# A change to a kernel

A Trainium2 kernel in raw Bass. Each change is traced through the code before it is run; then its result is given, and at the end why.

## The inputs

From the reference program:

~~~python
kernel_name = 'mk_seq_preln_d2_jaxref_r8_991cf0'
~~~

The reference program's inputs, by name, type and shape:

~~~text
L0_attn_x: float32 [1, 2048, 128]
L0_attn_in_proj_w: float32 [128, 512]
L0_attn_conv_w: float32 [256, 1, 4]
L0_attn_conv_b: float32 [256]
L0_attn_x_proj_w: float32 [256, 33]
L0_attn_dt_w: float32 [1, 256]
L0_attn_dt_b: float32 [256]
L0_attn_A_log: float32 [256, 16]
L0_attn_D_param: float32 [256]
L0_attn_out_proj_w: float32 [256, 128]
L0_ffn_shared_w1: float32 [512, 128]
L0_ffn_shared_w2: float32 [128, 512]
L0_ffn_experts_w1: float32 [8, 512, 128]
L0_ffn_experts_w2: float32 [8, 128, 512]
L0_ffn_gate_w: float32 [8, 128]
L1_attn_Wq_w: float32 [128, 128]
L1_attn_Wq_b: float32 [128]
L1_attn_Wk_w: float32 [128, 128]
L1_attn_Wk_b: float32 [128]
L1_attn_Wv_w: float32 [128, 128]
L1_attn_Wv_b: float32 [128]
L1_attn_convq_w: float32 [128, 128, 3]
L1_attn_convq_b: float32 [128]
L1_attn_convk_w: float32 [128, 128, 3]
L1_attn_convk_b: float32 [128]
L1_attn_qproj_w: float32 [128, 256]
L1_attn_qproj_b: float32 [128]
L1_attn_kproj_w: float32 [128, 256]
L1_attn_kproj_b: float32 [128]
L1_attn_tau1_w: float32 [256, 1, 3]
L1_attn_tau1_b: float32 [256]
L1_attn_tau2_w: float32 [16, 256, 1]
L1_attn_tau2_b: float32 [16]
L1_attn_del1_w: float32 [256, 1, 3]
L1_attn_del1_b: float32 [256]
L1_attn_del2_w: float32 [16, 256, 1]
L1_attn_del2_b: float32 [16]
L1_attn_out_w: float32 [128, 128]
L1_attn_out_b: float32 [128]
L1_ffn_W1: float32 [8, 128, 512]
L1_ffn_b1: float32 [8, 512]
L1_ffn_W2: float32 [8, 512, 128]
L1_ffn_b2: float32 [8, 128]
~~~

## The kernel

This version passes the check below. Parts that the changes do not touch are left out, as marked.

~~~python
from contextlib import ExitStack
import concourse.bass as bass
import numpy as np
from concourse import mybir
ALU = mybir.AluOpType
ACT = mybir.ActivationFunctionType
AX = mybir.AxisListType
F32 = mybir.dt.float32
BF16 = mybir.dt.bfloat16
T = 2048
NB = T // 128
NH = 16
NG = 16
C = 512
# ... lines 15 to 23 left out
    def wait_ge(self, sem, value):
        if value > self.past.get(sem.name, 0):
            self.past[sem.name] = value
            self.e.wait_ge(sem, value)
# ... lines 28 to 37 left out
def pull(gen, n=1):
    for _ in range(n):
        if gen is not None and next(gen, 0) == 0:
            return None
    return gen
def drain(gen):
    for _ in gen or ():
        pass
def idle(n):
    for _ in range(n):
        yield
def scan_order(p):
# ... lines 50 to 54 left out
    for k in range(-2, NS + 1):
# ... lines 56 to 93 left out
        if 0 <= k - 1 < NS:
            p["sums"](k - 1)
        if k % 16 == 13:
            drain(pgen)
            pgen = None
    drain(sgen)
    p["collect"](3)
    lgen = chain(p["later"](), p["combine"]())
    for _ in chain(p["epilog"](3), both(p["gates"](3), p["ffn"](3))):
# ... lines 103 to 123 stand in the diff
    def take(self, n=1):
        self.used += n
# ... lines 126 to 135 stand in the diff
    def next_max():
        if unit["max"] < (NG - 1) * HALVES:
            G, j = 1 + unit["max"] // HALVES, unit["max"] % HALVES
# ... lines 139 to 152 stand in the diff
            p["pv"](G, h // 2, h % 2, done[t // 2])
    def after(G, h):
        q, last = G // 4, G % 4 == 3
# ... lines 156 to 159 left out
        elif h == 3:
            p["turn"](G, maxs.take())
        elif last and h == 5:
            p["heads"](q, maxs.take())
        elif last and h == 7:
            p["project"](q, maxs.take())
        elif last and h == 9:
            p["normed"](q)
        elif last and h == 11:
            p["flip"](q, maxs.take())
        elif last and h == 15:
# ... lines 171 to 177 stand in the diff
        if G < 4:
            p["weights"](2 * G)
            p["weights"](2 * G + 1)
        for h in range(HALVES):
            t = HALVES * G + h
            p["score"](G, h // 2, h % 2, exps.take(2))
            done[t // 2] = exps.used
            next_max()
            if unit["max"] % HALVES == 2 and 0 < unit["max"] < (NG - 1) * HALVES:
                p["finish"](unit["max"] // HALVES, maxs.take())
            elif t == (NG - 1) * HALVES - LEAD_MAXIMA + 1:
# ... lines 189 to 202 stand in the diff
        S = Signals(nc, ctx)
        def sb(name, shape, dt=F32, stack=ctx):
            return stack.enter_context(nc.sbuf_tensor(name, shape, dt))
        PS = ctx.enter_context(nc.psum_tensor("PS", [128, 8, 512], F32))
        def bank(i):
            return PS[:, i, :]
        x_tok = sb("x_tok", [128, NB, 128])
        xnT = sb("xnT", [128, T + 2])
        XN = xnT[:, 1:T + 1]
        ident = sb("ident", [128, 128])
# ... lines 213 to 225 left out
        with ExitStack() as ph:
            def sa(name, shape, dt=F32):
                return sb(name, shape, dt, ph)
# ... lines 229 to 240 left out
            f_w1 = sa("f_w1", [128, 9, 512])
            f_w2 = sa("f_w2", [128, 9, 4, 128])
# ... lines 243 to 249 left out
            bc = nc.dram_tensor("bc", [4, 32, C], F32, kind="Internal").ap()
            U = [sa(f"U{i}", [128, 2, C]) for i in range(3)]
            ZS = [sa(f"ZS{i}", [128, 2, C]) for i in range(3)]
            DL = [sa(f"DL{i}", [128, 2, C]) for i in range(2)]
            DU = [sa(f"DU{i}", [128, 2, C]) for i in range(2)]
            ab = [sa(f"ab{i}", [128, 2, C])[:, :, :] for i in range(3)]
            wb = [sa(f"wb{i}", [128, 2, C])[:, :, :] for i in range(3)]
            pb = [sa(f"pb{i}", [128, 2, C])[:, :, :] for i in range(2)]
# ... lines 258 to 264 stand in the diff
            tmp = sa("tmp", [128, 4, 8])
            rank = sa("rank", [128, 4, 8])
            G = sa("G", [128, 4, 8])
            mx = sa("mx", [128, 4, 4])
        with ExitStack() as ph:
            def sa(name, shape, dt=F32):
                return sb(name, shape, dt, ph)
# ... lines 272 to 276 left out
            aa = sa("aa", [128, 16416])
# ... lines 278 to 290 left out
            Gh = sa("Gh", [128, NB, 8])
            G2 = sa("G2", [128, 4, 8])
            gT = sa("gT", [8, 512])
# ... lines 294 to 301 left out
            nm = aa[0:4, 6656:7168]
            n1, n2 = aa[0:4, 7168:7680], aa[0:4, 7680:8192]
            n3 = aa[0:4, 8192:8960].bitcast(BF16).rearrange("p (k t) -> p k t", k=3)
            rs = aa[:, 8960:8976]
            mx4 = aa[:, 9024:9024 + 64].rearrange("p (b h c) -> p b h c", b=4, h=4)
            mxh = aa[:, 9088:9104].rearrange("p (b h) -> p b h", b=4)
            at = aa[:, 9216:9728].rearrange("p (b d) -> p b d", b=4)
            att = aa[:, 9728:10240]
            hw1 = [aa[:, 10240 + 512 * x:10752 + 512 * x] for x in range(8)]
# ... lines 311 to 316 stand in the diff
        def meet(e, w, name):
            e.drain().then_inc(S("end_" + name), 1)
            for other in ("pe", "act", "dve", "pool", "sp"):
# ... lines 320 to 325 left out
        def max_banks(m):
            return PS[:, 3 + 2 * (m % 2):5 + 2 * (m % 2), :]
        def first_banks(u):
            return PS[:, (0, 3, 5)[u % 3]:(2, 5, 7)[u % 3], :]
        def freed(m):
            return S(f"m_free{m % 2}"), m // 2 + 1
        def tensor_program(e):
# ... lines 333 to 337 left out
            def prolog(tc):
                ts = slice(512 * tc, 512 * tc + 512)
# ... lines 340 to 359 left out
                for g in range(2):
# ... lines 361 to 364 left out
                    e.matmul(bank(7), w_in[:, 256 + 128 * g:384 + 128 * g], XN[:, ts], start=True, stop=True).then_inc(
# ... lines 366 to 380 left out
            def sums(k):
                tc, n = divmod(k, 16)
                for g in range(2):
# ... lines 384 to 386 left out
                    e.matmul(bank(g), ident[:, :], wb[k % 3][:, g, :], start=(n == 0), stop=(n == 15)).then_inc(
                        S("mm_sum"), 1)
            def epilog(tc):
# ... lines 390 to 396 stand in the diff
                                     w_out[:, g, :], start=(g == 0), stop=(g == 1))
                t.then_inc(S("mm_out"), 1)
                yield from idle(4)
                yield from idle(4)
# ... lines 401 to 405 left out
                w.wait_ge(S("e_ln"), tc + 1)
                for b in range(4):
                    t = e.matmul(bank(6)[:, 8 * b:8 * b + 8], XN[:, 512 * tc + 128 * b:512 * tc + 128 * b + 128],
# ... lines 409 to 440 stand in the diff
                    w.wait_ge(S("p_xn"), 4 * (4 + tc) + 4)
                    w.wait_ge(S("p_ln"), 4 + tc)
                    w.wait_ge(S("p_pp"), 48)
                    transposes(7, xn1, S("p_tp"))
                    yield
            def combine():
                for i, (cn, pn) in enumerate((("convq", "qproj"), ("convk", "kproj"))):
# ... lines 448 to 453 left out
                    t.then_inc(S("mm_comb"), 1)
                    yield from idle(3)
                    w.wait_ge(S("c_evac"), i + 1)
# ... lines 457 to 463 stand in the diff
            transposes(0, xn3, S("p_tp"))
            evac = 0
            for i, wn in ((1, "Wk"), (0, "Wq")):
                for q in range(4):
# ... lines 468 to 470 left out
                    e.matmul(bank(2 + evac % 4), W[wn][:, :], XN[:, 512 * q:512 * q + 512], start=True,
# ... lines 472 to 508 left out
            def take_max(m):
                if m >= 2:
                    w.wait_ge(*freed(m - 2))
# ... lines 512 to 528 left out
                    else:
                        w.wait_ge(S("f_max"), u - 2)
                    max_pair(first_banks(u), 0, pair, b, c).then_inc(S("mm_first"), 1)
# ... lines 532 to 537 stand in the diff
                for b in range(4):
                    t = e.transpose(to[0:4, 0, 128 * b:128 * b + 128], mxh[:, b, :], ident[:, :])
                t.then_inc(S("m_full"), 1)
            def take_exp(s):
                if s >= 3:
                    w.wait_ge(S("e_free"), s - 2)
# ... lines 544 to 554 left out
            def pv(G, kb, n, exps):
                K = 16 * G + kb
                cs = slice(256 * n, 256 * n + 256)
                w.wait_ge(S("e_free"), exps)
# ... lines 559 to 567 left out
            def turn(G, m):
                to = take_max(m)
# ... lines 570 to 574 left out
            def heads(q, m):
                to = take_max(m)
# ... lines 577 to 581 left out
            def project(q, m):
                to = take_max(m)
# ... lines 584 to 587 left out
                t.then_inc(S("m_full"), 1)
            def flip(q, m):
                to = take_max(m)
# ... lines 591 to 593 left out
                t.then_inc(S("m_full"), 1)
                slot["flip", q] = m
            def gates(q, m):
                to = take_max(m)
                w.wait_ge(S("h_gate"), 4 * q + 4)
                for b in range(4):
                    t = e.transpose(to[0:8, 0, 128 * b:128 * b + 128], Gh[:, 4 * q + b, :], ident[:, :])
                t.then_inc(S("m_full"), 1)
                slot["gates"] = m
            def bias(q, m):
                to = take_max(m)
                w.wait_ge(*freed(slot["gates"]))
                w.wait_ge(S("d_bias"), W_BIAS)
                for b in range(4):
                    t = e.matmul(to[:, 0, 128 * b:128 * b + 128], gT[:, 128 * b:128 * b + 128], h_b2[:, :],
                                 start=True, stop=True)
                t.then_inc(S("m_full"), 1)
            def up(i, s):
                x, j = divmod(i, 4)
                q = x // 8
                to = take_exp(s)
                w.wait_ge(S("d_exp"), W_EXPERTS)
                w.wait_ge(*freed(slot["flip", q]))
# ... lines 617 to 634 stand in the diff
            e.activation(Am[:, :], w_al[:, :, :].rearrange("p g n -> p (g n)"), ACT.Exp).then_inc(S("Am"), 1)
            w.wait_ge(S("Am"), 1)
            e.mul(Am[:, :], Am[:, :], -1.0).then_inc(S("Am"), 1)
            def prolog(tc):
                Ux, Zx = U[tc % 3], ZS[tc % 3]
                yield from idle(4)
                w.wait_ge(S("p_tp"), tc + 1)
                e.activation(XN[:, 512 * tc:512 * tc + 512], bank(7), ACT.Copy).then_inc(S("p_ln"), 1)
# ... lines 643 to 648 left out
                for g in range(2):
                    w.wait_ge(S("p_mm_z"), 2 * tc + g + 1)
                    w.wait_ge(S("yz"), 2 * (tc - 2))
                    e.activation(Zx[:, g, :], bank(7), ACT.Tanh, scale=0.5).then_inc(S("p_thz"), 1)
# ... lines 653 to 657 left out
                e.activation(row[0:33, :], bank(7)[0:33, :], ACT.Copy).then_inc(S("p_row"), 1)
                yield
                for g in range(2):
# ... lines 661 to 665 left out
                    e.activation(yy, bank(7), ACT.Abs, bias=w_db[:, g:g + 1]).then_inc(S("p_spa"), 1)
                    w.wait_ge(S("p_spa"), i + 1)
                    e.activation(yy, yy, ACT.Exp, scale=-1.0).then_inc(S("p_spe"), 1)
                    yield
                    for r in range(5):
# ... lines 671 to 674 left out
                        e.activation(bank(7), yy, ACT.Square, bias=cst[:, r:r + 1]).then_inc(S("p_sq"), 1)
                        yield from idle(2)
                    yield
            def rows(k):
                tc, n = divmod(k, 16)
                for g in range(2):
# ... lines 681 to 684 left out
                    e.activation(ab[k % 3][:, g, :], DL[tc % 2][:, g, :], ACT.Exp, scale=Am[:, c:c + 1]).then_inc(
                        S("a"), 1)
            def epilog(tc):
                yield from idle(9)
                w.wait_ge(S("e_tp"), tc + 1)
                w.wait_ge(S("p_mm_x"), 2 * min(tc + 2, 4))
                e.activation(XN[:, 512 * tc:512 * tc + 512], bank(6), ACT.Copy).then_inc(S("e_ln"), 1)
                yield from idle(3)
            def gates(tc):
# ... lines 694 to 705 stand in the diff
                for tc in range(3):
                    yield from idle(4)
                    w.wait_ge(S("p_tp"), 4 + tc + 1)
                    e.activation(XN[:, 512 * tc:512 * tc + 512], bank(7), ACT.Copy).then_inc(S("p_ln"), 1)
                    yield
            def combine():
                for i, cn in enumerate(("convq", "convk")):
                    yield
                    w.wait_ge(S("mm_comb"), i + 1)
                    e.activation(W[cn][:, :, :].rearrange("p j n -> p (j n)"), bank(7)[:, 0:384], ACT.Copy).then_inc(
# ... lines 716 to 720 left out
            e.activation(XN[:, 1536:2048], bank(0), ACT.Copy).then_inc(S("p_ln"), 1)
            def template(slot):
                w.wait_ge(S("tmpl"), 7)
                e.activation(QP[:, slot, :, :], tmpl[:, :].unsqueeze(2).to_broadcast([128, 8, 512]),
                             ACT.Copy).then_inc(S("q_tmpl"), 1)
            template(0)
            template(1)
            for evac in range(8):
# ... lines 729 to 731 left out
                e.activation(PD[i][:, 1 + 512 * q:513 + 512 * q], bank(2 + q), ACT.Identity,
                             bias=cols[:, i:i + 1]).then_inc(S("proj"), 1)
            def conv(i):
                for q in range(4):
                    w.wait_ge(S("mm_conv"), 4 * (1 - i) + q + 1)
                    e.activation(C3[i][:, 512 * q:512 * q + 512], bank(2 + q), ACT.Identity,
                                 bias=cols[:, 4 + i:5 + i]).then_inc(S("conv"), 1)
            def gate(i):
                out_, bcol, M = ((tauR, cols[:, 6:7], 128), (delT, cols[0:16, 7:8], 16))[i]
                for q in range(4):
                    w.wait_ge(S("mm_gates"), 4 * i + q + 1)
                    e.activation(out_[:, 512 * q:512 * q + 512], bank(2 + q)[0:M, :], ACT.Sigmoid,
                                 bias=bcol).then_inc(S("gate"), 1)
# ... lines 745 to 751 left out
            def finish(G, m):
                w.wait_ge(S("m_full"), m + 1)
# ... lines 754 to 757 left out
                e.activation(nm, max_banks(m)[0:4, 0, :], ACT.Copy).then_inc(freed(m)[0], 1)
            def score(G, kb, n, s):
                K = 16 * G + kb
                for hh in range(2):
# ... lines 762 to 764 left out
                    else:
                        w.wait_ge(S("pv"), 2 * (K - 2))
                    c = 512 * (2 * n + hh)
                    e.activation(Pt[K % 3][:, c:c + 512], bank((s + hh) % 3), ACT.Exp).then_inc(S("e_free"), 1)
            def heads(q, m):
                w.wait_ge(S("m_full"), m + 1)
                e.activation(att, max_banks(m)[:, 0, :], ACT.Copy).then_inc(freed(m)[0], 1)
            def flip(q, m):
                w.wait_ge(S("m_full"), m + 1)
# ... lines 774 to 795 stand in the diff
            e.memset(xnT[:, T + 1:T + 2], 0.0).then_inc(S("edge"), 1)
            w.wait_ge(S("d_scan"), W_SCAN)
            e.scalar_tensor_tensor(out=w_cv[:, :, :], in0=w_cv[:, :, :], scalar=0.5,
                                   in1=w_in[:, 0:256].unsqueeze(1).to_broadcast([128, 4, 256]), op0=ALU.mult,
                                   op1=ALU.mult).then_inc(S("half_w"), 1)
            e.tensor_scalar(w_cb[:, :], w_cb[:, :], 0.5, None, ALU.mult).then_inc(S("half_w"), 1)
            w.wait_ge(S("const"), 11)
            e.tensor_copy(bank(2), starts[:, :]).then_inc(S("starts"), 1)
            def norm(i, tc, xn, st, pre):
                for b in range(4):
                    e.bn_stats(st6[:, st + b, :], x_tok[:, 4 * tc + b, :]).then_inc(S(pre + "_st"), 1)
# ... lines 807 to 811 left out
                e.tensor_scalar(rstd[:, st:st + 4], mv[:, st:st + 4, 1], 1e-5, None, ALU.add).then_inc(
# ... lines 813 to 817 left out
                for b in range(4):
                    e.tensor_scalar(xn[:, b, :], x_tok[:, 4 * tc + b, :], mv[:, st + b, 0:1],
                                    rstd[:, st + b:st + b + 1], ALU.subtract, ALU.mult).then_inc(S(pre + "_xn"), 1)
                yield from idle(2)
            def prolog(tc):
# ... lines 823 to 887 left out
            def epilog(tc):
# ... lines 889 to 895 left out
                xs = x_tok[:, 4 * tc:4 * tc + 4, :].rearrange("p b d -> p (b d)")
                w.wait_ge(S("mm_out"), tc + 1)
                e.tensor_tensor(xs, xs, bank(6), ALU.add).then_inc(S("x_res"), 1)
# ... lines 899 to 903 left out
                e.tensor_copy(lg[:, :, :].rearrange("p b x -> p (b x)"), bank(6)[:, 0:32]).then_inc(S("logit"), 1)
                yield
            def gates(tc):
                n = 18 * tc
                def bc(v):
                    return v.unsqueeze(2).to_broadcast([128, 4, 8])
                def first_max(n, mv_, onehot):
                    e.tensor_reduce(mv_, lg[:, :, :], AX.X, ALU.max).then_inc(S("gt"), 1)
                    w.wait_ge(S("gt"), n + 1)
                    e.tensor_tensor(tmp[:, :, :], lg[:, :, :], bc(mv_), ALU.is_equal).then_inc(S("gt"), 1)
                    yield
                    w.wait_ge(S("gt"), n + 2)
                    w.wait_ge(S("tables"), 8)
                    e.tensor_tensor(tmp[:, :, :], tmp[:, :, :], rank[:, :, :], ALU.mult).then_inc(S("gt"), 1)
                    w.wait_ge(S("gt"), n + 3)
                    e.tensor_reduce(mx[:, 2, :], tmp[:, :, :], AX.X, ALU.max).then_inc(S("gt"), 1)
                    yield
                    w.wait_ge(S("gt"), n + 4)
                    e.tensor_tensor(onehot, tmp[:, :, :], bc(mx[:, 2, :]), ALU.is_equal).then_inc(S("gt"), 1)
                w.wait_ge(S("logit"), tc + 1)
                yield from first_max(n, mx[:, 0, :], oh[:, :, :])
                w.wait_ge(S("gt"), n + 5)
# ... lines 926 to 932 stand in the diff
                yield from idle(2)
                w.wait_ge(S("g_exp"), tc + 1)
                e.tensor_scalar(mx[:, 3, :], mx[:, 2, :], 2.0, 2.0, ALU.mult, ALU.add).then_inc(S("gt"), 1)
                w.wait_ge(S("gt"), n + 13)
                e.reciprocal(mx[:, 3, :], mx[:, 3, :]).then_inc(S("gt"), 1)
                w.wait_ge(S("gt"), n + 14)
                e.tensor_tensor(mx[:, 2, :], mx[:, 2, :], mx[:, 3, :], ALU.mult).then_inc(S("gt"), 1)
                yield
                e.tensor_tensor(oh[:, :, :], oh[:, :, :], bc(mx[:, 3, :]), ALU.mult).then_inc(S("gt"), 1)
                w.wait_ge(S("gt"), n + 15)
# ... lines 943 to 982 stand in the diff
                for i, (cn, pn) in enumerate((("convq", "qproj"), ("convk", "kproj"))):
                    yield from idle(2)
                    w.wait_ge(S("c_evac"), i + 1)
                    e.tensor_tensor(W[cn][:, 1, :], W[cn][:, 1, :], W[pn][:, 0, :], ALU.add).then_inc(S("c_w"), 1)
                    yield from idle(2)
                    w.wait_ge(S("mm_cbias"), i + 1)
                    e.tensor_tensor(cols[:, 4 + i:5 + i], cols[:, 4 + i:5 + i], bank(7)[:, 0:1], ALU.add).then_inc(
                        S("c_bias"), 1)
                    yield
            scan_order(IDLE | dict(prolog=prolog, clamp=clamp, scanP=scanP, mulW=mulW, scanX=scanX, collect=collect,
                                   epilog=epilog, gates=gates, ffn=ffn, later=later, combine=combine))
            meet(e, w, "dve")
            drain(norm(7, 3, xn3, 0, "p"))
            for i in range(2):
                for g in range(2):
# ... lines 998 to 1001 left out
                    e.tensor_scalar(c, xnT[:, 0:T], t1w[:, i, g, 0:1], t1w[:, i, g, 3:4], ALU.mult, ALU.add).then_inc(
                        S("t1"), 1)
                    for j in (1, 2):
                        w.wait_ge(S("t1"), n + j)
                        e.scalar_tensor_tensor(out=c, in0=xnT[:, j:j + T], scalar=t1w[:, i, g, j:j + 1], in1=c,
                                               op0=ALU.mult, op1=ALU.add).then_inc(S("t1"), 1)
# ... lines 1008 to 1056 left out
            def finish(G, m):
# ... lines 1058 to 1084 left out
            def project(q, m):
                xs = x_tok[:, 4 * q:4 * q + 4, :]
# ... lines 1087 to 1094 left out
            def normed(q):
                drain(slot["norm"])
            def flip(q, m):
# ... lines 1098 to 1102 left out
                def count(dst, src, m, n):
# ... lines 1104 to 1107 left out
                    e.tensor_reduce(dst, c16[:, :, 0:m], AX.X, ALU.add).then_inc(S("h_cnt"), 1)
                count(a_, s_, 16, n + 1)
                w.wait_ge(S("h_cnt"), n + 3)
                e.tensor_scalar(s_, s_, -1.0, None, ALU.mult).then_inc(S("h_cnt"), 1)
# ... lines 1112 to 1115 left out
                e.tensor_scalar(a_, tr, 16.0, 0.125, ALU.add, ALU.mult).then_inc(S("h_cnt"), 1)
                count(b_, a_, 4, n + 8)
                w.wait_ge(S("h_cnt"), n + 10)
                e.scalar_tensor_tensor(out=tr, in0=b_, scalar=-8.0, in1=tr, op0=ALU.mult, op1=ALU.add).then_inc(
                    S("h_cnt"), 1)
                w.wait_ge(S("h_cnt"), n + 11)
                e.tensor_scalar(tr, tr, 16.0, None, ALU.add).then_inc(S("h_cnt"), 1)
# ... lines 1123 to 1125 left out
                e.tensor_tensor(Gq, eA[:, 0, :, :], hb_, ALU.is_equal).then_inc(S("h_gate"), 1)
                e.tensor_tensor(G2[:, :, :], eA[:, 1, :, :], hb_, ALU.is_equal).then_inc(S("h_gate"), 1)
                w.wait_ge(S("h_gate"), 4 * q + 2)
                e.tensor_tensor(Gq, Gq, G2[:, :, :], ALU.add).then_inc(S("h_gate"), 1)
                w.wait_ge(S("h_gate"), 4 * q + 3)
                e.tensor_scalar(Gq, Gq, 0.5, None, ALU.mult).then_inc(S("h_gate"), 1)
            def bias(q, m):
                xs = x_tok[:, 4 * q:4 * q + 4, :].rearrange("p b d -> p (b d)")
# ... lines 1134 to 1153 stand in the diff
            w.wait_ge(S("const"), 1)
            e.affine_select(out=ident[:, :], in_=ident[:, :], compare_op=ALU.not_equal, fill=1.0, base=0,
# ... lines 1156 to 1162 left out
            e.memset(starts[:, 0:C:32], E20).then_inc(S("const"), 1)
# ... lines 1164 to 1167 left out
            def tables():
                for x in range(8):
                    e.memset(rank[:, :, x], 8.0 - x).then_inc(S("tables"), 1)
            def prolog(tc):
# ... lines 1172 to 1174 left out
                for g in range(2):
# ... lines 1176 to 1179 left out
                    e.tensor_tensor(DU[tc % 2][:, g, :], DL[tc % 2][:, g, :], U[tc % 3][:, g, :], ALU.mult).then_inc(
                        S("p_du"), 1)
                    yield
            def mulB(k):
# ... lines 1184 to 1187 left out
                e.tensor_tensor(wb[k % 3], DU[tc % 2][:, :, :], Bb[k % 3].unsqueeze(1).to_broadcast([128, 2, C]),
                                ALU.mult).then_inc(S("wB"), 1)
            def mulC(k):
                tc, n = divmod(k, 16)
                w.wait_ge(S("sX"), 2 * k + 2)
                w.wait_ge(S(f"d_C{k % 3}"), 16 * (k // 3 + 1))
                e.tensor_tensor(wb[k % 3], pb[k % 2], Cb[k % 3].unsqueeze(1).to_broadcast([128, 2, C]),
                                ALU.mult).then_inc(S("xC"), 1)
                if tc < 3:
                    e.tensor_copy(hl[:, :].rearrange("p (g n) -> p g n", g=2)[:, :, n:n + 1],
                                  pb[k % 2][:, :, C - 1:C]).then_inc(S("hl"), 1)
            def epilog(tc):
# ... lines 1200 to 1211 stand in the diff
                for c in (0, T + 1):
                    e.memset(PD[i][:, c:c + 1], 0.0).then_inc(S("pads"), 1)
            e.memset(tmpl[:, :], 0.0).then_inc(S("tmpl"), 1)
# ... lines 1215 to 1228 left out
            def finish(G, m):
                if G == 0:
                    return
                w.wait_ge(*freed(m))
# ... lines 1233 to 1243 left out
        def sync_program(e):
# ... lines 1245 to 1259 left out
            e.dma_start(f_w1[:, 0, :], A["L0_ffn_shared_w1"]).then_inc(S("d_ffn"), 16)
            e.dma_start(f_w1[:, 1:9, :], A["L0_ffn_experts_w1"].rearrange("e d h -> d e h")).then_inc(S("d_ffn"), 16)
            e.dma_start(f_w2[:, 0, :, :], A["L0_ffn_shared_w2"].rearrange("(k p) d -> p k d", p=128)).then_inc(
# ... lines 1263 to 1277 left out
            e.dma_start(bb[:, 0, :], A["L1_attn_Wv_b"].partition_broadcast(128)).then_inc(S("d_att"), 16)
            e.dma_start(bb[:, 1, :], A["L1_attn_out_b"].partition_broadcast(128)).then_inc(S("d_att"), 16)
            def prolog(tc):
                yield from idle(10)
                w.wait_ge(S("p_row"), tc + 1)
                e.dma_start(bc[tc], row[0:32, :]).then_inc(S("d_bc"), 16)
                yield from idle(25)
            def rows(k):
                tc, n = divmod(k, 16)
                w.wait_ge(S("d_bc"), 16 * (tc + 1))
                w.wait_ge(S("wB"), k - 2)
# ... lines 1289 to 1295 stand in the diff
                e.dma_start(sc[3 + k, :, :], kp[k]).then_inc(S("d_sk"), 16)
            w.wait_ge(S("d_sk"), 48)
            w.wait_ge(S("ones"), 1)
# ... lines 1299 to 1305 left out
            def load_q(qc):
# ... lines 1307 to 1310 left out
                if qc >= 2:
                    w.wait_ge(S("pv"), 128 * (qc - 1))
# ... lines 1313 to 1332 left out
            def finish(G, m):
# ... lines 1334 to 1342 left out
                if G % 4 == 1 and G < 13:
                    load_q(G // 4 + 1)
            def weights(x):
# ... lines 1346 to 1361 stand in the diff
            def _(e):
                tensor_program(e)
            @block.scalar
# ... lines 1365 to 1416 left out
~~~

## The check

Each version is built for the chip and then run in the instruction-level simulator with its race detector on. The run must end, and the outputs must be finite and agree with the reference within bounds. A version can fail by a data race, a semaphore race, a deadlock, NaN or inf, wrong values, a read of memory that it has not written, or a refusal by the build. The simulator fills memory that was never written with NaN and refuses most reads of bytes that still belong to an earlier tile. The race detector takes semaphore waits and drains, with what follows from them, as order. Queue order serves between TensorE's matmuls and transposes, except in the row-tile case below; on another engine it does not order a compute instruction's write after an earlier compute instruction's read, whatever the distance. It also counts as data races, when nothing orders them, two engines on one PSUM bank and 32-partition quadrant, reads included; two matmuls from different row tiles of one tiling mode into one bank and quadrant; and two Pool instructions in which different Q7 cores both read or both write the same 16 partitions, the cores being counted from each operand's start partition. A wait on an engine's compute instruction covers its earlier compute instructions. Most reads of SBUF or PSUM bytes last written under another tensor's name are refused, padding included.

## Change 1, to the kernel above

~~~diff
--- before.py
+++ after.py
@@ -103,21 +103,21 @@
         pull(lgen)
     drain(lgen)
 def both(a, b):
-    while next(a, 0) is None:
-        yield
+    while a is not None:
+        a = pull(a, 3)
         next(b)
         yield
     yield from b
 def nothing(*_):
     pass
-PROLOG, NORM, EPILOG, GATES, FFN = 35, 5, 12, 9, 41
+PROLOG, NORM, EPILOG, GATES, FFN = 35, 5, 12, 12, 41
 IDLE = dict(prolog=lambda tc: idle(PROLOG), epilog=lambda tc: idle(EPILOG), gates=lambda tc: idle(GATES),
             ffn=lambda tc: idle(FFN), later=lambda: idle(3 * NORM), combine=lambda: idle(10), tables=nothing,
             rows=nothing, mulW=nothing, mulB=nothing, scanX=nothing, scanP=nothing, mulC=nothing, clamp=nothing,
             collect=nothing, sums=nothing)
 HALVES = 32
 LEAD_MAXIMA = 10
-EXPERTS_BESIDE = False
+LAG = 3
 class Slots:
     def __init__(self):
         self.used = 0
@@ -126,10 +126,10 @@
         return self.used - n
 ATT_IDLE = {name: lambda *_: None for name in (
     "first", "maxima", "finish", "score", "pv", "evac", "turn", "heads", "project", "normed", "flip", "gates", "bias",
-    "up", "down", "weights")}
+    "up", "down", "fold", "weights")}
 def attention_order(p):
     exps, maxs = Slots(), Slots()
-    unit = dict(max=0, expert=0, ready=0)
+    unit = dict(max=0, expert=0)
     done = {}
     p["first"]()
     p["finish"](0, maxs.take())
@@ -139,14 +139,14 @@
             unit["max"] += 1
             p["maxima"](G, j, maxs.take())
     def next_expert():
-        i, down = divmod(unit["expert"], 2)
-        if i >= 132 or not down and i < 128 and i // 32 >= unit["ready"]:
-            return
+        i = unit["expert"]
         unit["expert"] += 1
-        if not down and i < 128:
+        if i < 128:
             p["up"](i, exps.take())
-        elif down and i >= 4:
-            p["down"](i - 4, maxs.take())
+        if LAG <= i < 128 + LAG:
+            p["down"](i - LAG)
+        if i >= 32 and i % 32 == LAG + 3:
+            p["fold"](i // 32 - 1, maxs.take())
     def next_pv(t):
         if t >= 0:
             G, h = divmod(t, HALVES)
@@ -171,7 +171,6 @@
             p["gates"](q, maxs.take())
         elif last and h == 17:
             p["bias"](q, maxs.take())
-            unit["ready"] = q + 1
     for _ in range(LEAD_MAXIMA):
         next_max()
     for G in range(NG):
@@ -189,14 +188,12 @@
                 p["finish"](NG - 1, maxs.take())
             next_pv(t - 2)
             after(G - 1, h)
-            if EXPERTS_BESIDE and h % 2 == 0:
-                next_expert()
     for h in range(HALVES):
         if h < 2:
             next_pv(NG * HALVES + h - 2)
         after(NG - 1, h)
         next_expert()
-    while unit["expert"] < 264:
+    while unit["expert"] < 128 + LAG + 4:
         next_expert()
 def build(nc, A, out):
     with ExitStack() as ctx:
@@ -258,7 +255,12 @@
             Bb = [sa(f"Bb{i}", [128, C])[:, :] for i in range(3)]
             Cb = [sa(f"Cb{i}", [128, C])[:, :] for i in range(3)]
             TH = [sa(f"TH{i}", [128, C])[:, :] for i in range(3)]
-            HB1 = [sa(f"HB{i}", [128, C])[:, :] for i in range(8)]
+            HB1 = [sa(f"HB{i}", [128, C])[:, :] for i in range(6)]
+            gT0 = sa("gT0", [8, C])
+            gd = nc.dram_tensor("gd", [4, 8, C], F32, kind="Internal").ap()
+            GB = [sa(f"GB{i}", [128, C])[:, :] for i in range(3)]
+            GO = [sa(f"GO{i}", [128, C])[:, :] for i in range(2)]
+            FO = sa("FO", [128, C])
             xn2 = sa("xn2", [128, 4, 128])
             lg = sa("lg", [128, 4, 8])
             oh = sa("oh", [128, 4, 8])
@@ -311,6 +313,10 @@
             hw2 = ([aa[:, 14336 + 512 * x:14848 + 512 * x] for x in range(4)]
                    + [tauR[:, 512 * x:512 * x + 512] for x in range(4)])
             HB3 = [hb[:, 512 * x:512 * x + 512] for x in range(8)]
+            gh = nc.dram_tensor("gh", [4, 8, 512], F32, kind="Internal").ap()
+            HG = [aa[:, 512 * x:512 * x + 512] for x in range(4)]
+            HO = [aa[:, 2048 + 512 * x:2560 + 512 * x] for x in range(2)]
+            HA = [aa[:, 3072 + 512 * x:3584 + 512 * x] for x in range(2)]
             ov = out.rearrange("o (b p) d -> p (o b) d", p=128)
         def flat(v):
             return v.rearrange("p g c -> p (g c)")
@@ -390,7 +396,7 @@
                 Ux = U[tc % 3]
                 yield
                 w.wait_ge(S("yz"), 2 * tc + 2)
-                w.wait_ge(S("x_ffn"), 36 * tc)
+                w.wait_ge(S("x_ffn"), tc)
                 for j in range(4):
                     for g in range(2):
                         t = e.matmul(bank(6)[:, 128 * j:128 * j + 128], Ux[:, g, 128 * j:128 * j + 128],
@@ -409,32 +415,45 @@
                                  f_g[:, :], start=True, stop=True)
                 t.then_inc(S("mm_gate"), 1)
                 yield from idle(2)
-            def down(tc, x, blocks):
-                for b in blocks:
-                    w.wait_ge(S("hid"), 36 * tc + 4 * x + 4)
-                    if x:
-                        w.wait_ge(S("x_ffn"), 4 * (9 * tc + x))
-                    else:
-                        w.wait_ge(S("logit"), tc + 1)
-                    for j in range(4):
-                        t = e.matmul(bank(6)[:, 128 * b:128 * b + 128],
-                                     HB1[(36 * tc + 4 * x + j) % 8][:, 128 * b:128 * b + 128], f_w2[:, x, j, :],
-                                     start=(j == 0), stop=(j == 3))
-                    t.then_inc(S("mm_down"), 1)
+            def gates(tc):
+                yield from idle(9)
+                w.wait_ge(S("gt"), 18 * tc + 18)
+                for b in range(4):
+                    t = e.transpose(bank(6)[0:8, 128 * b:128 * b + 128], G[:, b, :], ident[:, :])
+                t.then_inc(S("mm_gT"), 1)
+                yield
+                yield from idle(2)
+            def down(i):
+                tc, n = divmod(i, 36)
+                w.wait_ge(S("hid"), i + 1)
+                if n % 4 == 0:
+                    w.wait_ge(S("gated"), 9 * tc + n // 4)
+                    w.wait_ge(S("g_row"), tc + 1)
+                e.matmul(bank(6), f_w2[:, n // 4, n % 4, :], HB1[i % 6], start=(n % 4 == 0),
+                         stop=(n % 4 == 3)).then_inc(S("mm_down"), 1)
             def ffn(tc):
                 ts = slice(512 * tc, 512 * tc + 512)
-                for x in range(9):
-                    for j in range(4):
-                        i = 36 * tc + 4 * x + j
-                        w.wait_ge(S("hid"), i - 1)
-                        e.matmul(bank(4 + i % 2), f_w1[:, x, 128 * j:128 * j + 128], XN[:, ts], start=True,
-                                 stop=True).then_inc(S("mm_up"), 1)
-                        if x:
-                            down(tc, x - 1, ((), (0, 1), (2,), (3,))[j])
-                        yield
-                for blocks in ((), (0, 1), (2,), (3,), ()):
-                    down(tc, 8, blocks)
-                    yield
+                for n in range(36):
+                    i = 36 * tc + n
+                    w.wait_ge(S("hid"), i - 1)
+                    e.matmul(bank(4 + i % 2), f_w1[:, n // 4, 128 * (n % 4):128 * (n % 4) + 128], XN[:, ts], start=True,
+                             stop=True).then_inc(S("mm_up"), 1)
+                    if n % 4 == 3:
+                        down(i - 3)
+                    if n % 4 != 2 and n >= 3:
+                        down(i - 2)
+                    yield
+                down(36 * tc + 34)
+                down(36 * tc + 35)
+                yield
+                yield
+                w.wait_ge(S("gated"), 9 * tc + 9)
+                w.wait_ge(S("ffn_sum"), 8 * tc + 8)
+                for b in range(4):
+                    t = e.transpose(bank(6)[:, 128 * b:128 * b + 128], FO[:, 128 * b:128 * b + 128], ident[:, :])
+                t.then_inc(S("mm_fold"), 1)
+                yield
+                yield from idle(2)
             def later():
                 for tc in range(3):
                     yield from idle(4)
@@ -457,7 +476,7 @@
                     e.matmul(bank(7)[:, 0:1], W[pn][:, 1, :], cols[:, 2 + i:3 + i], start=True, stop=True).then_inc(
                         S("mm_cbias"), 1)
                     yield from idle(2)
-            scan_order(IDLE | dict(prolog=prolog, sums=sums, epilog=epilog, ffn=ffn, later=later,
+            scan_order(IDLE | dict(prolog=prolog, sums=sums, epilog=epilog, gates=gates, ffn=ffn, later=later,
                                    combine=combine))
             meet(e, w, "pe")
             w.wait_ge(S("p_xn"), 32)
@@ -532,6 +551,7 @@
             def maxima(G, j, m):
                 w.wait_ge(S(f"d_q{G // 4 % 2}"), q_rows(G // 4))
                 max_pair(take_max(m), G, j // 4 % 2, j // 8, j % 4).then_inc(S("m_full"), 1)
+                slot["max", m % 2] = m
             def finish(G, m):
                 to = take_max(m)
                 w.wait_ge(S("neg"), G + 1)
@@ -617,18 +637,25 @@
                 e.matmul(to, hw1[x % 8][:, 128 * j:128 * j + 128], XN[:, 512 * q:512 * q + 512], start=True,
                          stop=True).then_inc(S("e_full"), 1)
                 slot["hid", i] = s + 1
-            def down(d, m):
-                x, b = divmod(d, 4)
+            def down(d):
+                x, j = divmod(d, 4)
+                w.wait_ge(S("e_free"), slot["hid", d])
+                if x >= 2:
+                    w.wait_ge(S("x_gated"), x - 1)
+                else:
+                    w.wait_ge(*freed(slot["max", x]))
+                e.matmul(bank(4 + 2 * (x % 2)), hw2[x % 8][:, 128 * j:128 * j + 128], HB3[d % 8], start=(j == 0),
+                         stop=(j == 3)).then_inc(S("x_full"), 1)
+            def fold(q, m):
                 to = take_max(m)
-                w.wait_ge(S("e_free"), slot["hid", 4 * x + 3])
-                for j in range(4):
-                    t = e.matmul(to[:, 0, 0:128], HB3[(4 * x + j) % 8][:, 128 * b:128 * b + 128],
-                                 hw2[x % 8][:, 128 * j:128 * j + 128], start=(j == 0), stop=(j == 3))
+                w.wait_ge(S("x_sum"), 8 * q + 8)
+                for b in range(4):
+                    t = e.transpose(to[:, 0, 128 * b:128 * b + 128], HA[q % 2][:, 128 * b:128 * b + 128], ident[:, :])
                 t.then_inc(S("m_full"), 1)
             slot = {}
             attention_order(ATT_IDLE | dict(first=first, maxima=maxima, finish=finish, score=score, pv=pv, turn=turn,
                                             heads=heads, project=project, flip=flip, gates=gates, bias=bias, up=up,
-                                            down=down))
+                                            down=down, fold=fold))
         def scalar_program(e):
             w = Waits(e)
             w.wait_ge(S("d_scan"), W_SCAN)
@@ -694,12 +721,21 @@
                 yield from idle(5)
                 w.wait_ge(S("gt"), 18 * tc + 12)
                 e.activation(mx[:, 2, :], mx[:, 2, :], ACT.Exp).then_inc(S("g_exp"), 1)
-                yield from idle(4)
+                yield from idle(5)
+                w.wait_ge(S("mm_gT"), tc + 1)
+                w.wait_ge(S("d_gd"), 16 * tc)
+                e.activation(gT0[:, :], bank(6)[0:8, :], ACT.Copy).then_inc(S("g_row"), 1)
+                yield from idle(2)
             def ffn(tc):
-                for i in range(36 * tc, 36 * tc + 36):
+                for n in range(36):
+                    i = 36 * tc + n
                     w.wait_ge(S("mm_up"), i + 1)
                     w.wait_ge(S("hid"), i - 2)
                     e.activation(TH[i % 3], bank(4 + i % 2), ACT.Tanh, scale=0.5).then_inc(S("th"), 1)
+                    if n == 6:
+                        w.wait_ge(S("mm_down"), 36 * tc + 4)
+                        w.wait_ge(S("mm_fold"), tc)
+                        e.activation(FO[:, :], bank(6), ACT.Copy, scale=0.5).then_inc(S("gated"), 1)
                     yield
                 yield from idle(5)
             def later():
@@ -774,22 +810,20 @@
                 e.activation(XN[:, 512 * q:512 * q + 512], max_banks(m)[:, 0, :], ACT.Copy).then_inc(freed(m)[0], 1)
             def gates(q, m):
                 w.wait_ge(S("m_full"), m + 1)
+                w.wait_ge(S("d_gh"), 16 * q)
                 e.activation(gT[:, :], max_banks(m)[0:8, 0, :], ACT.Copy).then_inc(freed(m)[0], 1)
             def up(i, s):
                 x, j = divmod(i, 4)
                 w.wait_ge(S("e_full"), s + 1)
                 w.wait_ge(S("d_bias"), W_BIAS)
-                if x >= 2:
-                    w.wait_ge(S("m_full"), slot[4 * (x - 2) + 3] + 1)
+                if i >= 8:
+                    w.wait_ge(S("x_full"), i - 7)
                 else:
                     w.wait_ge(S("d_sd"), 48)
                 e.activation(HB3[i % 8], bank(s % 3), ACT.Relu, bias=h_b1[:, x % 8, j:j + 1]).then_inc(
                     S("e_free"), 1)
-            def down(d, m):
-                slot[d] = m
-            slot = {}
             attention_order(ATT_IDLE | dict(finish=finish, score=score, heads=heads, flip=flip,
-                                            gates=gates, up=up, down=down))
+                                            gates=gates, up=up))
         def vector_program(e):
             w = Waits(e)
             e.memset(xnT[:, 0:1], 0.0).then_inc(S("edge"), 1)
@@ -926,7 +960,7 @@
                 e.scalar_tensor_tensor(out=lg[:, :, :], in0=oh[:, :, :], scalar=-3.0e38, in1=lg[:, :, :], op0=ALU.mult,
                                        op1=ALU.add).then_inc(S("gt"), 1)
                 w.wait_ge(S("gt"), n + 6)
-                w.wait_ge(S("x_ffn"), 36 * tc)
+                w.wait_ge(S("mm_gT"), tc)
                 yield from first_max(n + 6, mx[:, 1, :], G[:, :, :])
                 w.wait_ge(S("gt"), n + 11)
                 e.tensor_tensor(mx[:, 2, :], mx[:, 1, :], mx[:, 0, :], ALU.subtract).then_inc(S("gt"), 1)
@@ -943,40 +977,40 @@
                 e.tensor_tensor(G[:, :, :], G[:, :, :], bc(mx[:, 2, :]), ALU.mult).then_inc(S("gt"), 1)
                 w.wait_ge(S("gt"), n + 17)
                 e.tensor_tensor(G[:, :, :], G[:, :, :], oh[:, :, :], ALU.add).then_inc(S("gt"), 1)
-                yield from idle(2)
+                yield from idle(5)
             def hide(i):
                 w.wait_ge(S("th"), i + 1)
-                w.wait_ge(S("mm_down"), 4 * (i // 4 - 1))
-                e.scalar_tensor_tensor(out=HB1[i % 8], in0=TH[i % 3], scalar=1.0, in1=bank(4 + i % 2), op0=ALU.add,
+                w.wait_ge(S("mm_down"), i - 5)
+                e.scalar_tensor_tensor(out=HB1[i % 6], in0=TH[i % 3], scalar=1.0, in1=bank(4 + i % 2), op0=ALU.add,
                                        op1=ALU.mult).then_inc(S("hid"), 1)
-            def add_expert(tc, x):
-                n = 4 * (9 * tc + x)
-                for b in range(4):
-                    xs = x_tok[:, 4 * tc + b, :]
-                    w.wait_ge(S("mm_down"), n + 4)
-                    w.wait_ge(S("gt"), 18 * tc + 18)
-                    if x:
-                        w.wait_ge(S("x_ffn"), n - 4 + b + 1)
-                    e.scalar_tensor_tensor(out=xs, in0=bank(6)[:, 128 * b:128 * b + 128],
-                                           scalar=G[:, b, x - 1:x] if x else 0.5, in1=xs, op0=ALU.mult,
-                                           op1=ALU.add).then_inc(S("x_ffn"), 1)
+            def gate_expert(tc, x):
+                n = 8 * tc + x - 1
+                w.wait_ge(S("mm_down"), 36 * tc + 4 * x + 4)
+                w.wait_ge(S(f"d_G{n % 3}"), 16 * (n // 3 + 1))
+                w.wait_ge(S("ffn_sum"), n - 1)
+                e.scalar_tensor_tensor(out=GO[x % 2], in0=bank(6), scalar=1.0, in1=GB[n % 3], op0=ALU.mult,
+                                       op1=ALU.mult).then_inc(S("gated"), 1)
             def ffn(tc):
-                for x in range(9):
-                    for j in range(4):
-                        i = 36 * tc + 4 * x + j
-                        if i > 36 * tc:
-                            hide(i - 1)
-                        if j == 0 and x >= 2:
-                            add_expert(tc, x - 2)
-                        yield
+                for n in range(36):
+                    i = 36 * tc + n
+                    if n:
+                        hide(i - 1)
+                    if n % 4 == 2 and n >= 10:
+                        gate_expert(tc, n // 4 - 1)
+                    yield
                 hide(36 * tc + 35)
-                add_expert(tc, 7)
-                yield from idle(4)
-                add_expert(tc, 8)
+                yield
+                gate_expert(tc, 8)
+                yield
+                yield
+                xs = x_tok[:, 4 * tc:4 * tc + 4, :].rearrange("p b d -> p (b d)")
+                w.wait_ge(S("mm_fold"), tc + 1)
+                e.tensor_tensor(xs, xs, bank(6), ALU.add).then_inc(S("x_ffn"), 1)
+                yield
                 yield
             def later():
                 for tc in range(3):
-                    w.wait_ge(S("x_ffn"), 36 * (tc + 1))
+                    w.wait_ge(S("x_ffn"), tc + 1)
                     w.wait_ge(S("p_pp"), 48)
                     yield from norm(4 + tc, tc, xn1, 4 * (tc % 2), "p")
             def combine():
@@ -1134,20 +1168,33 @@
                 w.wait_ge(S("m_full"), m + 1)
                 e.tensor_tensor(xs, xs, max_banks(m)[:, 0, :], ALU.add).then_inc(freed(m)[0], 1)
                 slot["bias", q] = m
-            def down(d, m):
-                x, b = divmod(d, 4)
+            def down(d):
+                x, j = divmod(d, 4)
+                if j < 3:
+                    return
                 q = x // 8
-                xs = x_tok[:, 4 * q + b, :]
+                w.wait_ge(S("x_full"), d + 1)
+                w.wait_ge(S(f"d_H{x % 4}"), 16 * (x // 4 + 1))
+                if x % 8 == 0:
+                    w.wait_ge(S("folded"), q - 1)
+                    w.wait_ge(S("x_sum"), x)
+                    e.scalar_tensor_tensor(out=HA[q % 2], in0=bank(4 + 2 * (x % 2)), scalar=1.0, in1=HG[x % 4],
+                                           op0=ALU.mult, op1=ALU.mult).then_inc(S("x_gated"), 1)
+                    e.drain().then_inc(S("x_sum"), 1)
+                    return
+                w.wait_ge(S("x_sum"), x)
+                e.scalar_tensor_tensor(out=HO[x % 2], in0=bank(4 + 2 * (x % 2)), scalar=1.0, in1=HG[x % 4],
+                                       op0=ALU.mult, op1=ALU.mult).then_inc(S("x_gated"), 1)
+                w.wait_ge(S("x_gated"), x + 1)
+                e.tensor_tensor(HA[q % 2], HA[q % 2], HO[x % 2], ALU.add).then_inc(S("x_sum"), 1)
+            def fold(q, m):
+                xs = x_tok[:, 4 * q:4 * q + 4, :].rearrange("p b d -> p (b d)")
                 w.wait_ge(S("m_full"), m + 1)
-                w.wait_ge(S("h_gate"), 4 * q + 4)
-                w.wait_ge(*freed(slot["x", b] if x % 8 else slot["bias", q]))
-                e.scalar_tensor_tensor(out=xs, in0=max_banks(m)[:, 0, 0:128],
-                                       scalar=Gh[:, 4 * q + b, x % 8:x % 8 + 1], in1=xs, op0=ALU.mult,
-                                       op1=ALU.add).then_inc(freed(m)[0], 1)
-                slot["x", b] = m
+                w.wait_ge(*freed(slot["bias", q]))
+                e.tensor_tensor(xs, xs, max_banks(m)[:, 0, :], ALU.add).then_inc(freed(m)[0], 1)
             slot = {}
             attention_order(ATT_IDLE | dict(first=first, maxima=maxima, finish=finish, evac=evac, turn=turn,
-                                            project=project, normed=normed, flip=flip, bias=bias, down=down))
+                                            project=project, normed=normed, flip=flip, bias=bias, down=down, fold=fold))
         def gpsimd_program(e):
             w = Waits(e)
             e.memset(ident[:, :], 0.0).then_inc(S("const"), 1)
@@ -1200,12 +1247,26 @@
                 yield from idle(6)
                 power(tc, 8 + 4 * (tc % 2), "e")
                 yield from idle(6)
+            def ffn(tc):
+                def add(x):
+                    n = 8 * tc + x - 1
+                    w.wait_ge(S("gated"), 9 * tc + x + 1)
+                    w.wait_ge(S("ffn_sum"), n)
+                    e.tensor_tensor(FO[:, :], FO[:, :], GO[x % 2], ALU.add).then_inc(S("ffn_sum"), 1)
+                for n in range(36):
+                    if n % 4 == 2 and n >= 10:
+                        add(n // 4 - 1)
+                    yield
+                yield
+                add(8)
+                yield
+                yield from idle(3)
             def later():
                 for tc in range(3):
                     yield
                     power(4 + tc, 4 * (tc % 2), "p")
                     yield from idle(4)
-            scan_order(IDLE | dict(tables=tables, prolog=prolog, mulB=mulB, mulC=mulC, epilog=epilog, later=later))
+            scan_order(IDLE | dict(tables=tables, prolog=prolog, mulB=mulB, mulC=mulC, epilog=epilog, ffn=ffn, later=later))
             meet(e, w, "pool")
             power(7, 0, "p")
             for i in range(2):
@@ -1289,7 +1350,30 @@
                 e.dma_start(Bb[k % 3], bc[tc, n, :].partition_broadcast(128)).then_inc(S(f"d_B{k % 3}"), 16)
                 w.wait_ge(S("xC"), k - 2)
                 e.dma_start(Cb[k % 3], bc[tc, 16 + n, :].partition_broadcast(128)).then_inc(S(f"d_C{k % 3}"), 16)
-            scan_order(IDLE | dict(prolog=prolog, rows=rows))
+            def gates(tc):
+                yield from idle(11)
+                w.wait_ge(S("g_row"), tc + 1)
+                e.dma_start(gd[tc], gT0[:, :]).then_inc(S("d_gd"), 16)
+                yield
+            def ffn(tc):
+                def gate_row(x):
+                    n = 8 * tc + x - 1
+                    w.wait_ge(S("d_gd"), 16 * (tc + 1))
+                    if x <= 3:
+                        w.wait_ge(S("gated"), 9 * tc)
+                    else:
+                        w.wait_ge(S("gated"), 9 * tc + x - 2)
+                    e.dma_start(GB[n % 3], gd[tc, x - 1, :].partition_broadcast(128)).then_inc(S(f"d_G{n % 3}"), 16)
+                for n in range(36):
+                    if n == 4:
+                        gate_row(1)
+                        gate_row(2)
+                        gate_row(3)
+                    elif n in (12, 16, 20, 24, 28):
+                        gate_row(n // 4 + 1)
+                    yield
+                yield from idle(5)
+            scan_order(IDLE | dict(prolog=prolog, rows=rows, gates=gates, ffn=ffn))
             meet(e, w, "sp")
             w.wait_ge(S("k_parts"), 5)
             for k in range(3):
@@ -1346,16 +1430,22 @@
                 e.dma_start(hw1[x], A["L1_ffn_W1"][x]).then_inc(S("d_exp"), 16)
                 e.dma_start(hw2[x].rearrange("p (k d) -> p k d", k=4),
                             A["L1_ffn_W2"][x].rearrange("(k p) d -> p k d", p=128)).then_inc(S("d_exp"), 16)
-            def down(d, m):
-                x, b = divmod(d, 4)
-                q = x // 8
-                slot[b] = m
-                if x % 8 == 7 and b == 3:
-                    w.wait_ge(*freed(slot[2]))
-                    w.wait_ge(*freed(slot[3]))
-                    e.dma_start(ov[:, 4 * q:4 * q + 4, :], x_tok[:, 4 * q:4 * q + 4, :]).then_inc(S("d_out"), 16)
-            slot = {}
-            attention_order(ATT_IDLE | dict(finish=finish, weights=weights, down=down))
+            def gates(q, m):
+                w.wait_ge(*freed(m))
+                e.dma_start(gh[q], gT[:, :]).then_inc(S("d_gh"), 16)
+            def up(i, s):
+                if i % 4 == 0:
+                    x = i // 4
+                    w.wait_ge(S("d_gh"), 16 * (x // 8 + 1))
+                    if x >= 4:
+                        w.wait_ge(S("x_gated"), x - 3)
+                    else:
+                        w.wait_ge(S("pv"), 32 * NG)
+                    e.dma_start(HG[x % 4], gh[x // 8, x % 8, :].partition_broadcast(128)).then_inc(S(f"d_H{x % 4}"), 16)
+            def fold(q, m):
+                w.wait_ge(*freed(m))
+                e.dma_start(ov[:, 4 * q:4 * q + 4, :], x_tok[:, 4 * q:4 * q + 4, :]).then_inc(S("d_out"), 16)
+            attention_order(ATT_IDLE | dict(finish=finish, weights=weights, gates=gates, up=up, fold=fold))
             w.wait_ge(S("d_out"), 64)
         with nc.Block() as block:
             @block.tensor
~~~

### Trace

1. Hunks in order.
 - `both` pulls gates three steps per yield; GATES 9→12; EXPERTS_BESIDE goes, LAG = 3 comes.
 - `next_expert`: per-i up, down(i-3), fold; loop to 135.
 - Layer 0 buffers: HB1 8→6, new gT0, gd, GB×3, GO×2, FO.
 - Layer 1: gh in DRAM; HG, HO, HA inside aa[0:4096].
 - Tensor: epilog waits x_ffn ≥ tc; gates transposes G into bank 6; down is transposed into bank 6; fold transpose. Attention: down into banks 4/6, fold through max slots.
 - Scalar: g_row copy, FO from the shared expert, d_gh wait, up waits x_full.
 - Vector: gate_expert, x_ffn once per tc; attention down, fold.
 - Pool: FO += GO. Sync: gd, GB, gh, HG DMAs, output on fold.

2. Does `both` still terminate and keep engines aligned? `pull(a,3)` returns None when exhausted. With 12 yields: four calls consume 12, and the fifth finds the end, so five `next(b)` and five yields. Each engine must give 12 yields or the same group count. Tensor: 9+1+2 = 12. Scalar: 5+5+2 = 12. Sync: 11+1 = 12. Vector: first_max has 2 yields, twice = 4, plus idle(2), one yield, idle(5) = 12; lines 926-932 show none beyond what is printed except possibly hidden ones, and the old total of 9 was 4+2+1+2. Pool idle(12). Aligned.

3. Does ffn have 41 yields everywhere? Tensor: 36+2+1+2 = 41. Scalar: 36+5. Vector: 36, then 1+2+2 = 41. Pool: 36+1+1+3 = 41. Sync: 36+5. All agree, though semaphores carry the order in any case.

4. Could interleaving deadlock, since `both` runs five ffn steps beside gates? `both` emits gates' three steps first, then one ffn step. Tensor transposes G on the tenth gates step, that is in group 4, after ffn trips 0-2. Trip n=3 calls down(i-3) and down(i-2), in group 5 (the fifth `next(b)` runs n=4 only if counted from 0: calls 1..5 run n=0..4). Call 4 runs n=3 after group 4, which contains gates steps 10-12, so the transpose precedes down(0). down(0) waits `gated ≥ 9*tc` and `g_row ≥ tc+1`. Scalar emits g_row in its gates: 5 idles, exp at step 6, idle(5) covers 6-10, g_row runs in step 11, group 4, before ffn n=3. Scalar has issued ffn n=0..2 before; tanh n=2 waits mm_up and `hid ≥ i-2`. Vector hides i-1 at n. Vector's final gt=18 comes in gates step 8 (4 yields, 2 idles, one yield → code after runs in step 8), group 3, ahead of n=2. Tensor up n=2 waits hid ≥ i-1, meaning hide(0), which vector issues at n=1. No cycle.

5. Is HB1 with six slots drained? hide(i) waits `mm_down ≥ i-5`, so down(i-6) is finished. Down order on tensor: n=3: down 0,1; n=4: down 2; n=5: down 3; n=6: none; n=7: down 4,5; n=8: 6. At n=7 up waits hid ≥ 6, i.e. hide(5), mm_down ≥ 0. Up n=11 needs hide(9), mm_down ≥ 4; available. down(4) at n=7 waits gated ≥ 9tc+1, from scalar n=6 needing mm_down 4, issued n=5. Scalar n=6 tanh waits hid i-2. Fine. down(8) at n=11: gated +2: vector gate_expert(1) at n=10. It needs mm_down 8: down(7) at n=9. Vector at n=10 has hidden 9, whose wait is mm_down ≥ 4. Tensor n=10 up needs hid ≥ 9, hide(8), issued at n=9. No loop. down(32) at n=35 waits for gate_expert(7) at n=34; mm_down 32 comes from down(31) at n=33. Closed.

6. Is the gated semaphore raced by two engines? Scalar increments once per tc, vector eight times. Scalar's wait at tc is on mm_down 36tc+4; down(0) waited for gated 9tc, and vector's next increment follows down(4), which waited for scalar's increment. Strictly serial. ffn_sum on Pool is self-ordered by `ffn_sum ≥ n`.

7. FO hazards. Scalar writes after mm_fold ≥ tc; the fold waited ffn_sum 8tc, so Pool's earlier accesses are covered transitively. Pool's add waits gated 9tc+x+1, hence scalar's write. The GO write at n waits ffn_sum ≥ n-1, meaning add index n-2 is finished; GO[x%2] with x≥1 repeats every two, also across tc (x=8 even, next x=1 odd). The fold matmul waits ffn_sum 8tc+8.

8. GB: three slots by n%3. gate_row x≥4 waits gated 9tc+x-2, covering expert x-3 (gated 9tc+x-3+1). For x ≤ 3, gated 9tc covers all of the previous chunk. Sync position: gate_row(x) at n=12 is x=4, waits gated 9tc+2, expert 1 at vector n=10. DMA semaphore d_G{n%3}: 16*(n//3+1), one in flight per slot, ordered by the gated wait. gT0 rewrite waits d_gd. The DRAM gd read waits d_gd. Sync at n=4 waits g_row, already issued. Scan rows on SP queue can be delayed but these waits do not depend on later rows visibly.

9. Bank 6 readers: epilog of tc+1 waits x_ffn ≥ tc, and `mm_gT` write into bank 6[0:8]: it waits gt 18tc+18, transitively after logit (vector read). down(0) waits g_row. fold waits gated 9tc+9. Vector x_res for tc+1 waits mm_out. G rewrite: first_max for G waits mm_gT ≥ tc, covering the transpose of tc-1; G's only former reader, add_expert, is gone. `lg` is untouched.

10. Space: HB1 loses 4096 bytes; gT0 2048, GB 6144, GO 4096, FO 2048 add 14336; net +10240 bytes per partition. The total needs hidden allocations, so no sum can be formed. Printed phase pieces: x_tok 8192, xnT 8200, f_w1 18432, f_w2 18432, U/ZS 24576, DL/DU 16384, ab/wb/pb 32768, Bb/Cb/TH 18432, HB1 12288. That is about 158 KiB with the new names added at 14 KiB; the omitted w_*, xn, row etc. remain unseen against the Trainium skill's 208 KiB. The second phase adds no SBUF tensor.

11. Attention aa[0:4096]: names reuse bytes of the same tensor aa, so the cross-name refusal does not apply. Who used aa[0:4096]? Probably Pt and similar, six KiB-element region 0..6656 (Pt three × 2048 would be 6144). HG writes wait pv ≥ 512 (32*NG) for x<4. pv counts: `pv ≥ 2*(K-2)`, 256 K's × 2 = 512: all pv done, hence all exps' outputs read. HO and HA writes by vector: after x_full and d_H, whose DMA waited pv. Ordered, if Pt is the only occupant.

12. Can sync's HG wait deadlock? up(0) is issued after the last next_pv: in h=0, next_pv, after, next_expert; the last pv (t=511) is issued at h=1. Sync's up(0) at h=0 waits pv 512. Tensor up(0) at h=0 does not wait on HG, and pv at h=1 follows. Fine. gates(q=3) on sync come at h=15, after up i=0..14; these belong to q=0. x<4 waits only.

13. Down uses banks 4 and 6, while max slots use `max_banks(m)[:,0]`, banks 3 and 5 (with 4, 6 second). Remaining max users after the loop: turn, heads, project, flip, gates, bias, fold; do any use the second bank? Those printed use index 0. turn and evac are hidden. x<2 waits freed(slot["max", x]): last maxima with parity x; parity 0 owns banks 3-4, parity 1 owns 5-6; x=0 → bank 4, matching. turn at G=15 needs `[0]` only if its output fits 512 columns; [128 × ...] is unseen. 

14. Layer 1 accumulators. HA[q%2] write waits folded ≥ q-1: does anything increment `folded`? Search: tensor fold increments m_full; vector fold increments freed(m)[0]; no `folded` increment printed. For q=0 the value is -1, q=1 is 0: no wait emitted by `value > past(0)`. For q=2 the value is 1, so vector waits for `folded ≥ 1`.

15. Could it be incremented in lines left out? Tensor fold's final increment is S("m_full") and vector's is freed(m)[0]; all new code stands in the diff, and the old code had no fold. Nothing untouched could count folds, so vector blocks at d=67 (x=16). Then x_gated stays at 16, tensor's down for x=18 waits x_gated ≥ 17, scalar's HB3 waits x_full, and the last d_out never reaches 64.

16. Earlier faults? h2 `gT` rewrite waits d_gh; the matmul bias reads it under freed. x_sum drain increments: x=0 first, ordered. Vector fold(1) is queued at i=70, after the blocked d=67, so it cannot help either.

17. Layer 0 and the first layer 1 chunk close. The forecast is a certain stall on the vector engine at the third chunk's first expert, on every schedule, with `folded` never raised.

Verdict before the run: it deadlocks (chance of passing: 4 in 100).

### Result

The version deadlocked.

~~~text
DeadlockException: Deadlock detected!
simulate(): machine quiescent with 40 timeline(s) still parked — deadlock:
  Core 0: DVE is stuck at I-15052 (EventSemaphore, just before kernel.py:1181): folded (Sem235) is 0 and must be >= 1. Nothing found on this core adds to it.
  Core 0: ACT is stuck at I-11017 (EventSemaphore, just before kernel.py:823): e_full (Sem163) is 1100 and must be >= 1101. PE I-73
~~~

## Trying a fix

Steps 14 and 15 found it: DVE's `folded` (Sem235) is 0, needs 1, and has no producer. ACT's `e_full` 1100 of 1101 follows; the message is cut at PE. Vector's `fold(q - 2)` already waits `m_full` past those transposes, so the dead wait can go.

~~~diff
--- before.py
+++ after.py
@@ -1177,5 +1177,4 @@
                 w.wait_ge(S(f"d_H{x % 4}"), 16 * (x // 4 + 1))
                 if x % 8 == 0:
-                    w.wait_ge(S("folded"), q - 1)
                     w.wait_ge(S("x_sum"), x)
                     e.scalar_tensor_tensor(out=HA[q % 2], in0=bank(4 + 2 * (x % 2)), scalar=1.0, in1=HG[x % 4],
~~~

Vector runs `fold(0)` at i = 38 and `fold(1)` at i = 70, before experts 16 and 24 overwrite `HA` at i = 70 and 102; within i = 70 `down` comes first, but `HA[0]` needs only `fold(0)`. Each `m_full` wait covers Tensor's reads, and `x_sum` covers Vector's own. Chunks 2 and 3 and the final values are still untested, but their printed waits close. Chance of passing: 88 in 100.

The patched version passed the check.

The pass confirms that the wait added no needed order: all four chunks finish with values within bounds, in the simulator and not on a chip. The patch cures the fault and gives up nothing of the change, neither the transposed `down` nor any overlap. Another place to mend is the wait's own line: for q ≥ 2 it could name `freed` of the slot that `fold(q - 2)` used.

## Why change 1 failed

The deciding rule, that a wait no instruction raises never ends, comes from the code and the message; thresholds of zero or less hid it, since `Waits.wait_ge` emits no wait for them. Before the change there was no `HA`: each sum into `x_tok` waited for `freed` of the last. The code settles that a chip would hang on the same wait; not run.

The trace in hindsight. The forecast was right, by the true cause: step 14 decided it, and step 15 reached `down` for x=18.

Step 10 is false: "about 158 KiB with the new names added at 14 KiB". The listed pieces sum to 157704 bytes, 154 KiB, without the new names; with them the sum is 172040 bytes, 168 KiB.

Step 15 is false in "scalar's HB3 waits x_full": ACT stops earlier in `up(76)`, on `e_full` ≥ 1101. Its `x_full` wait of 69 would be met, as 72 had been issued.

Four smaller slips do not touch the verdict. Step 4 puts trip n=3 "in group 5"; it runs in group 4, as the same step then says. Step 8 has "Sync at n=4 waits g_row"; `gate_row` there waits `d_gd` and `gated`, and the `g_row` wait stands in Sync's `gates`. Step 9 has "epilog of tc+1 waits x_ffn ≥ tc"; `epilog(tc)` waits for tc, so the epilog of tc+1 waits for tc+1, which is what covers the read of bank 6 in chunk tc. Step 12 has "up(0) is issued after the last next_pv"; up(0) comes at h=0 and the last pv at h=1, as the same step then says.

Steps 11 and 13 rested on left-out lines: "Probably Pt" and the unseen `turn`. The patched version keeps those lines and the new buffers and passed, which settles these doubts and the space for the check.

To carry over. When a change adds a semaphore wait, search for the instruction that increments that name, and evaluate the threshold for each trip. A threshold of zero or less in the first trips hides a missing increment until a later one.
